# A change to a kernel

A Trainium2 kernel in raw Bass. Each change is traced through the code before it is run; then its result is given, and at the end why.

## The inputs

From the reference program:

~~~python
kernel_name = 'mk_macaron_d2_jaxref_r8_b60e42'
~~~

The reference program's inputs, by name, type and shape:

~~~text
L0_attn_x: float32 [16, 256, 128]
L0_attn_w_qkv: float32 [6, 128, 384]
L0_attn_w_out: float32 [6, 128, 128]
L0_attn_b_out: float32 [6, 128]
L0_attn_gamma: float32 [6, 128]
L0_attn_beta: float32 [6, 128]
L0_ffn_gate_w: float32 [8, 128]
L0_ffn_w_gate: float32 [8, 64, 128]
L0_ffn_w_up: float32 [8, 64, 128]
L0_ffn_w_down: float32 [8, 128, 64]
L1_attn_W_in: float32 [128, 512]
L1_attn_conv_k: float32 [4, 1, 256]
L1_attn_conv_b: float32 [256]
L1_attn_W_xproj: float32 [256, 48]
L1_attn_W_dt: float32 [16, 256]
L1_attn_b_dt: float32 [256]
L1_attn_A_log: float32 [256, 16]
L1_attn_D: float32 [256]
L1_attn_W_out: float32 [256, 128]
L1_ffn_wqkv: float32 [2, 128, 1536]
L1_ffn_q_scale: float32 [2, 64]
L1_ffn_k_scale: float32 [2, 64]
L1_ffn_wo: float32 [2, 512, 128]
L1_ffn_ln_g: float32 [2, 128]
L1_ffn_ln_b: float32 [2, 128]
L1_ffn_w1: float32 [2, 128, 682]
L1_ffn_b1: float32 [2, 682]
L1_ffn_w2: float32 [2, 341, 128]
L1_ffn_b2: float32 [2, 128]
~~~

## The kernel

This version passes the check below. Parts that the changes do not touch are left out, as marked.

~~~python
from contextlib import ExitStack
import numpy as np
import concourse.bass as bass
from concourse import mybir
FP32 = mybir.dt.float32
BF16 = mybir.dt.bfloat16
ALU = mybir.AluOpType
ACT = mybir.ActivationFunctionType
AX = mybir.AxisListType
P = 128
SEQS, SEQ_LEN, DIM = 16, 256, 128
TOKENS = SEQS * SEQ_LEN
# ... lines 13 to 21 left out
    def sem(self, name):
        if name not in self.sems:
            self.sems[name] = self.stack.enter_context(self.nc.semaphore(name))
        return self.sems[name]
# ... lines 26 to 32 left out
def load_stage(k):
    nc, dram = k.nc, k.dram
    k.psum = k.stack.enter_context(nc.psum_tensor("psum", [P, 8, 512], FP32))
# ... lines 36 to 78 left out
def settle(eng, sem, value):
    eng.wait_ge(sem, value)
    eng.nop(nofuse=True)
# ... lines 82 to 93 left out
def norm_statistics(k, dve, b, t, tile):
    nc = k.nc
    for j in range(b.tiles):
        last = nc.vector.bn_stats(b.stats[:, j, :], tile(j))
    last.then_inc(b.stats_done, 1)
    settle(dve, b.stats_done, t + 1)
    for j in range(b.tiles):
        last = nc.vector.bn_aggr(b.mv[:, j, :], b.stats[:, j, :])
    last.then_inc(b.mean_done, 1)
    dve.wait_ge(b.mean_done, t + 1)
    nc.vector.tensor_scalar(b.var_eps[:], b.mv[:, :, 1], EPS, None, ALU.add).then_inc(b.var_ready, 1)
# ... lines 105 to 107 left out
def norm_apply(k, dve, b, t, out, tile, done):
    dve.wait_ge(b.rstd_ready, t + 1)
    for j in range(b.tiles):
        last = k.nc.vector.tensor_scalar(out(j), tile(j), b.mv[:, j, 0:1], b.rstd[:, j:j + 1],
                                         ALU.subtract, ALU.mult)
    last.then_inc(*done)
def moe_stage(k, name):
# ... lines 115 to 119 left out
    W = GT * P
    C = MOE_CHUNKS
    with ExitStack() as mem:
# ... lines 123 to 222 left out
        def row_statistics(dve, t, u):
# ... lines 224 to 226 left out
            settle(dve, front, FRONT * t + 1)
# ... lines 228 to 231 left out
            nc.vector.tensor_scalar(var_eps[:, u, :], mv[:, u, :, 1], EPS, None, ALU.add).then_inc(var_ready, 1)
        def normalize(dve, t, u):
            dve.wait_ge(rstd_ready, t + 1)
            for j in range(GT):
                last = nc.vector.tensor_scalar(h[:, u, j, :], x[:, bass.ts(GT * t + j, 1), :], mv[:, u, j, 0:1],
                                               rstd[:, u, j:j + 1], ALU.subtract, ALU.mult)
            last.then_inc(h_ready, 1)
        def choose(dve, t, u):
# ... lines 240 to 247 left out
            nc.vector.tensor_tensor(ranked[:, u], is_top[:, u], rank[:], ALU.mult).then_inc(front, 1)
# ... lines 249 to 254 left out
            nc.vector.tensor_scalar(rw[:, u, :], tanh[:, u, :], 0.5, 0.5, ALU.mult, ALU.add).then_inc(front, 1)
            dve.wait_ge(front, FRONT * t + 6)
            for j in range(GT):
                last = nc.vector.tensor_scalar(hs[:, u, j, :], h[:, u, j, :], rw[:, u, j:j + 1], None, ALU.mult)
            last.then_inc(hs_ready, 1)
        def hidden(dve, t, u, c):
            s = c % 2
            dve.wait_ge(silu_ready, C * t + c + 1)
            nc.vector.tensor_tensor(su[:, s, :], silu[:, s, :], slot(s, 1), ALU.mult).then_inc(su_ready, 1)
            dve.wait_ge(su_ready, C * t + c + 1)
            nc.vector.tensor_tensor(hid[:, s, :], su[:, s, :], slot(s, 2), ALU.mult).then_inc(hid_ready, 1)
        def dve_work(dve, t, u, n, un):
# ... lines 267 to 275 left out
            if t is not None:
                dve.wait_ge(out_ready, t + 1)
                nc.vector.scalar_tensor_tensor(tiles(x, t), bank(u).rearrange("p (j f) -> p j f", f=DIM), 0.5,
                                               tiles(x, t), ALU.mult, ALU.add)
        def act_work(act, t, u, n, un):
            for c in range(C):
# ... lines 282 to 284 left out
                if n is not None and c == 1:
                    act.wait_ge(hT_in_psum, n + 1)
                    nc.scalar.activation(hT[:, un, :], bank(un), ACT.Copy).then_inc(hT_ready, 1)
                if n is not None and c == 2:
                    act.wait_ge(top_ready, n + 1)
                    nc.scalar.activation(tanh[:, un, :], top[:, un, :], ACT.Tanh, scale=0.5).then_inc(tanh_ready, 1)
            if n is not None:
                act.wait_ge(hsT_in_psum, n + 1)
                nc.scalar.activation(hsT[:, un, :], bank(un), ACT.Copy)
                nc.scalar.activation(maskT[:, un, :], mask_bank[0:EXPERTS, :], ACT.Copy).then_inc(hsT_ready, 1)
# ... lines 295 to 312 left out
def linear_attention_stage(k, name="lin"):
# ... lines 314 to 316 left out
    T = SEQ_LEN // P
# ... lines 318 to 320 left out
    gamma, beta, bias = k.const["lin_gamma"], k.const["lin_beta"], k.const["lin_bias"]
    w_dram = k.dram["lin_w"]
    with ExitStack() as mem:
# ... lines 324 to 327 left out
        hT = sb("hT", [P, S, SEQ_LEN])
        neg_max = sb("neg_max", [P, S, 1 + T])
        expq_T = sb("expq_T", [P, S, SEQ_LEN])
# ... lines 331 to 363 left out
        def q_ps(s): return psum[:, s, 0:SEQ_LEN]
        def k_ps(s): return psum[:, s, SEQ_LEN:2 * SEQ_LEN]
        def F_ps(s): return psum[:, s, 0:P]
        def out_ps(s): return psum[:, s, SEQ_LEN:2 * SEQ_LEN]
        def tr_ps(s): return psum[:, 4 + s, 0:SEQ_LEN]
# ... lines 369 to 455 left out
        def dve_scale_q(dve, l, g, s):
# ... lines 457 to 460 left out
            for j in range(T):
                last = nc.vector.tensor_scalar(expq[:, s, j, :], tr_ps(s)[:, j * P:(j + 1) * P],
                                               inv[:, s, 1 + j:2 + j], None, ALU.mult)
            last.then_inc(expq_ready, 1)
        def dve_scale_M(dve, l, g, s):
            dve.wait_ge(MT_in_psum, unit(l, g, s) + 1)
            nc.vector.tensor_scalar(MT[:, s, :], MT_ps(s), inv[:, s, 0:1], None, ALU.mult).then_inc(MT_ready, 1)
        def dve_work(dve, l, p, g, nxt):
# ... lines 469 to 479 left out
            for s in range(S):
# ... lines 481 to 483 left out
                nc.vector.tensor_tensor(rows, out_ps(s).rearrange("p (j f) -> p j f", f=DIM), rows,
                                        ALU.add).then_inc(y_ready, 1)
        def act_front(act, l, g, before=None):
            for s in range(S):
                settle(act, hT_in_psum, unit(l, g, s) + 1)
                if before is not None:
                    settle(act, out_in_psum, unit(*before, s) + 1)
                nc.scalar.activation(hT[:, s, :], tr_ps(s), ACT.Identity, bias=beta[:, bass.ts(l, 1)],
                                     scale=gamma[:, bass.ts(l, 1)]).then_inc(hT_ready, 1)
        def act_exp(act, l, g, s):
            act.wait_ge(max_ready, unit(l, g, s) + 1)
            nc.scalar.activation(expq_T[:, s, :], q_ps(s), ACT.Exp, bias=neg_max[:, s, 0:1],
                                 accum_out=sums[:, s, 0:1])
            for j in range(T):
                last = nc.scalar.activation(expk[:, s, j, :], k_ps(s)[:, j * P:(j + 1) * P], ACT.Exp,
                                            bias=neg_max[:, s, 1 + j:2 + j], accum_out=sums[:, s, 1 + j:2 + j])
            last.then_inc(exp_ready, 1)
        def act_G(act, l, g, s):
            act.wait_ge(G_in_psum, unit(l, g, s) + 1)
            nc.scalar.activation(G[:, s, :], G_ps(s), ACT.Copy).then_inc(G_ready, 1)
        def act_F(act, l, g, s):
            act.wait_ge(F_in_psum, unit(l, g, s) + 1)
            nc.scalar.activation(F[:, s, :], F_ps(s), ACT.Copy).then_inc(F_ready, 1)
# ... lines 507 to 516 left out
        def pool_front(pool, l, g):
            norm_rstd(k, pool, inner, GROUPS * l + g)
            pool.wait_ge(h_ready, GROUPS * l + g + 1)
            for s in range(S):
                rows = y[:, bass.ts(S * g + s, T), :]
                nc.gpsimd.tensor_tensor(rows, rows, bias[:, bass.ts(l, 1), :].broadcast_to([P, T, DIM]),
                                        ALU.add).then_inc(bias_added, 1)
# ... lines 524 to 526 left out
        with nc.Block() as block:
# ... lines 528 to 530 left out
                    sp.dma_start(w[:, p, :], w_dram[p]).then_inc(w_loaded[p], 16)
                with sp.Fori(0, LAYERS // 2 - 1) as i:
                    for p in range(2):
                        sp.wait_ge(out_in_psum, SEQS * (2 * i + p + 1))
                        sp.dma_start(w[:, p, :], w_dram[bass.ts(2 * i + p + 2, 1)].rearrange("a p n -> p (a n)"))\
                          .then_inc(w_loaded[p], 16)
            @block.tensor
            def _(pe):
                run(pe, pe_work, pe_front)
            @block.vector
            def _(dve):
                with dve.Fori(0, GROUPS // 2) as i:
                    def x_tile(b):
                        return lambda j: x[:, bass.ts(S * T * (2 * i + b) + j, 1), :]
                    for b in range(2):
                        norm_statistics(k, dve, outer[b], i, x_tile(b))
                    for b in range(2):
                        norm_apply(k, dve, outer[b], i, lambda j: y_tile(2 * i + b, j), x_tile(b), (y_ready, S))
                run(dve, dve_work, dve_front)
                dve.wait_ge(y_ready, SEQS * (LAYERS + 1))
                with dve.Fori(0, GROUPS) as g:
                    rows = bass.ts(g, S * T)
                    nc.vector.tensor_tensor(x[:, rows, :], x[:, rows, :], y[:, rows, :], ALU.add)
            @block.scalar
            def _(act):
                run(act, act_work, act_front)
            @block.gpsimd
            def _(pool):
                with pool.Fori(0, GROUPS // 2) as i:
                    for b in range(2):
                        norm_rstd(k, pool, outer[b], i)
                run(pool, pool_work, pool_front)
SSM_INNER, SSM_STATE, SSM_RANK, SSM_TAPS = 256, 16, 16, 4
def state_space_stage(k, name="ssm"):
    nc, psum, x = k.nc, k.psum, k.x
    GT = 4
    GROUPS = TILES // GT
    W = GT * P
    GS = W // SEQ_LEN
    C = SSM_INNER // P
    N = SSM_STATE
    PAD = SSM_TAPS - 1
    DEPTH = 4
    GATE_AT, OUT_AT = 3, 4
    LAG = 2
    w_in, w_x, w_dt, w_out = k.const["ssm_win"], k.const["ssm_wx"], k.const["ssm_wdt"], k.const["ssm_wout"]
    taps, conv_b, b_dt, skip = k.const["ssm_taps"], k.const["ssm_convb"], k.const["ssm_bdt"], k.const["ssm_d"]
    a_log, pick = k.const["ssm_alog"], k.const["ssm_pick"]
    with ExitStack() as mem:
        def sb(n, shape, dtype=FP32):
            return k.sbuf(f"{name}_{n}", shape, dtype, mem)
        A = sb("A", [P, C, N])
        h = sb("h", [P, GT, P])
        hT = sb("hT", [P, W])
        padded = sb("padded", [P, C, GS, PAD + SEQ_LEN])
        conv = sb("conv", [P, C, GS, SEQ_LEN])
        u_act = sb("u_act", [P, 2, C, W])
        z_act = sb("z_act", [P, 2, C, W])
        bc = sb("bc", [P, 2, W], BF16)
        high = sb("high", [P, W], BF16)
        rest = sb("rest", [P, W])
        dt_low = sb("dt_low", [SSM_RANK, W])
        soft = sb("soft", [P, C, W])
        soft_pos = sb("soft_pos", [P, C, W])
        dt = sb("dt", [P, 2, C, W])
        dtu = sb("dtu", [P, 2, C, W])
        decay = sb("decay", [P, DEPTH, C * GS, SEQ_LEN])
        drive = sb("drive", [P, DEPTH, C, W])
        state = sb("state", [P, DEPTH, C, W])
        c_row = sb("c_row", [P, DEPTH, W])
        read = sb("read", [P, DEPTH, C, W])
        gated = sb("gated", [P, C, W])
        norm = add_norm_buffers(k, f"{name}_norm", f"{name}_norm", GT, mem)
        A_exp_ready = k.sem(f"{name}_A_exp_ready")
        A_ready = k.sem(f"{name}_A_ready")
        starts_zero = k.sem(f"{name}_starts_zero")
        padding_zero = k.sem(f"{name}_padding_zero")
        h_ready = k.sem(f"{name}_h_ready")
        hT_in_psum = k.sem(f"{name}_hT_in_psum")
        hT_ready = k.sem(f"{name}_hT_ready")
        xin_in_psum = k.sem(f"{name}_xin_in_psum")
        xin_ready = k.sem(f"{name}_xin_ready")
        z_in_psum = k.sem(f"{name}_z_in_psum")
        conv_steps = k.sem(f"{name}_conv_steps")
        u_ready = k.sem(f"{name}_u_ready")
        xdbl_in_psum = k.sem(f"{name}_xdbl_in_psum")
        split_steps = k.sem(f"{name}_split_steps")
        bc_ready = k.sem(f"{name}_bc_ready")
        dt_in_psum = k.sem(f"{name}_dt_in_psum")
        soft_steps = k.sem(f"{name}_soft_steps")
        soft_ready = k.sem(f"{name}_soft_ready")
        dt_ready = k.sem(f"{name}_dt_ready")
        dtu_ready = k.sem(f"{name}_dtu_ready")
        rows_in_psum = k.sem(f"{name}_rows_in_psum")
        decay_ready = k.sem(f"{name}_decay_ready")
        c_ready = k.sem(f"{name}_c_ready")
        drive_ready = k.sem(f"{name}_drive_ready")
        state_ready = k.sem(f"{name}_state_ready")
        read_ready = k.sem(f"{name}_read_ready")
        y_added = k.sem(f"{name}_y_added")
        y_left = k.sem(f"{name}_y_left")
        gated_ready = k.sem(f"{name}_gated_ready")
        out_in_psum = k.sem(f"{name}_out_in_psum")
        x_done = k.sem(f"{name}_x_done")
        def b_bank(n): return psum[:, n % 2, :]
        def c_bank(n): return psum[:, 2 + n % 2, :]
        def y_bank(c): return psum[:, 4 + c, :]
        FA, FB = psum[:, 6, :], psum[:, 7, :]
        def run(eng, work, first, front, last):
            for n in range(N):
                front(eng, n, 0, 0)
            first(eng)
            work(eng, 0, 0, 1, None)
            work(eng, 1, 1, 2, 0)
            with eng.Fori(1, GROUPS // 2 - 1) as i:
                work(eng, 2 * i, 0, 2 * i + 1, 2 * i - 1)
                work(eng, 2 * i + 1, 1, 2 * i + 2, 2 * i)
            work(eng, GROUPS - 2, 0, GROUPS - 1, GROUPS - 3)
            work(eng, GROUPS - 1, 1, None, GROUPS - 2)
            last(eng)
        def ahead(t, u, nxt, m):
            return (t, u, m) if m < N else (nxt, 1 - u, m - N)
        def pe_front(pe, n, t, u, prev=None):
            if n == 3:
                pe.wait_ge(h_ready, t + 1)
                for j in range(GT):
                    last = nc.tensor.transpose(FB[:, j * P:(j + 1) * P], h[:, j, :], k.ident[:])
                last.then_inc(hT_in_psum, 1)
            if n == 4:
                pe.wait_ge(hT_ready, t + 1)
                if prev is not None:
                    pe.wait_ge(x_done, prev + 1)
                for c, bank in enumerate((FA, FB)):
                    last = nc.tensor.matmul(bank, w_in[:, c * P:(c + 1) * P], hT[:], start=True, stop=True)
                last.then_inc(xin_in_psum, 1)
            if n == 5:
                pe.wait_ge(xin_ready, t + 1)
                for c, bank in enumerate((FA, FB)):
                    last = nc.tensor.matmul(bank, w_in[:, (C + c) * P:(C + c + 1) * P], hT[:], start=True, stop=True)
                last.then_inc(z_in_psum, 1)
            if n == 9:
                pe.wait_ge(u_ready, t + 1)
                for c in range(C):
# ... lines 674 to 680 stand in the diff
        def rows(t, u, n):
            nc.tensor.matmul(b_bank(n), pick[:, n, :], bc[:, u, :], start=True, stop=True)
            nc.tensor.matmul(c_bank(n), pick[:, N + n, :], bc[:, u, :], start=True, stop=True).then_inc(rows_in_psum, 1)
        def pe_rows_ahead(pe, t, u, nxt, n):
            g, v, m = ahead(t, u, nxt, n + 2)
            if g is not None:
# ... lines 687 to 693 stand in the diff
            if n == 0 and before is not None:
                pe.wait_ge(y_left, before + 1)
            for c in range(C):
                last = nc.tensor.matmul(y_bank(c), k.ident[:], read[:, n % DEPTH, c, :],
                                        start=(n == 0), stop=(n == N - 1))
            last.then_inc(y_added, 1)
        def pe_out(pe, t):
            pe.wait_ge(gated_ready, t + 1)
            for j in range(GT):
                for c in range(C):
                    last = nc.tensor.matmul(FA[:, j * P:(j + 1) * P], gated[:, c, j * P:(j + 1) * P],
# ... lines 705 to 711 stand in the diff
            for n in range(N):
                pe_rows_ahead(pe, t, u, nxt, n)
                if n >= LAG:
                    accumulate(pe, t, n - LAG, prev)
                elif prev is not None:
                    accumulate(pe, prev, N + n - LAG, None)
                if n == OUT_AT and prev is not None:
                    pe_out(pe, prev)
                if nxt is not None:
                    pe_front(pe, n, nxt, 1 - u, prev)
        def pe_last(pe):
            for n in range(N - LAG, N):
                accumulate(pe, GROUPS - 1, n, None)
            pe_out(pe, GROUPS - 1)
        def dve_front(dve, n, t, u):
            def tile(j): return x[:, bass.ts(GT * t + j, 1), :]
            if n == 2:
# ... lines 729 to 752 stand in the diff
                nc.vector.tensor_copy(high[96:P, :], rest[96:P, :]).then_inc(split_steps, 1)
                nc.vector.tensor_copy(bc[64:96, u, :], rest[64:96, :])
                dve.wait_ge(split_steps, 3 * t + 3)
                nc.vector.tensor_tensor(bc[96:P, u, :], rest[96:P, :], high[96:P, :], ALU.subtract).then_inc(bc_ready, 1)
# ... lines 757 to 764 stand in the diff
                last = nc.vector.scalar_tensor_tensor(gated[:, c, :], u_act[:, u, c, :], skip[:, c:c + 1],
                                                      y_bank(c), ALU.mult, ALU.add)
            last.then_inc(y_left, 1)
        def pool_gate(pool, t, u):
            settle(pool, y_left, t + 1)
            nc.gpsimd.tensor_tensor(gated[:], gated[:], z_act[:, u], ALU.mult).then_inc(gated_ready, 1)
        def dve_out(dve, t):
            dve.wait_ge(out_in_psum, t + 1)
            group = x[:, bass.ts(t, GT), :]
            nc.vector.tensor_tensor(group, FA.rearrange("p (j f) -> p j f", f=DIM), group, ALU.add).then_inc(x_done, 1)
        def dve_drive(dve, t, u, n):
            if n == 0:
                dve.wait_ge(dtu_ready, t + 1)
            dve.wait_ge(rows_in_psum, N * t + n + 1)
            dve.wait_ge(state_ready, N * t + n + 1)
            nc.vector.tensor_tensor(drive[:, n % DEPTH], dtu[:, u],
                                    psum[:, n % 2:n % 2 + 1, :].broadcast_to([P, C, W]), ALU.mult).then_inc(drive_ready, 1)
        def dve_scan(dve, t, n):
            idx = N * t + n
            dve.wait_ge(drive_ready, idx + 1)
            dve.wait_ge(decay_ready, idx + 1)
            dve.wait_ge(read_ready, idx + 1)
            nc.vector.tensor_tensor_scan(state[:, n % DEPTH].rearrange("p c w -> p (c w)"),
                                         decay[:, n % DEPTH].rearrange("p s l -> p (s l)"),
                                         drive[:, n % DEPTH].rearrange("p c w -> p (c w)"), 0.0, ALU.mult, ALU.add)\
              .then_inc(state_ready, 1)
        def dve_first(dve):
            dve_drive(dve, 0, 0, 0)
        def dve_work(dve, t, u, nxt, prev):
            for n in range(N):
                g, v, m = ahead(t, u, nxt, n + 1)
                if g is not None:
                    dve_drive(dve, g, v, m)
                dve_scan(dve, t, n)
                if prev is not None:
                    if n == 2:
                        dve_gate(dve, prev, 1 - u)
                    if n == OUT_AT:
                        dve_out(dve, prev)
                if nxt is not None:
                    dve_front(dve, n, nxt, 1 - u)
        def dve_last(dve):
            dve_gate(dve, GROUPS - 1, 1)
            dve_out(dve, GROUPS - 1)
        def act_front(act, n, t, u):
            if n == 3:
                act.wait_ge(hT_in_psum, t + 1)
                nc.scalar.activation(hT[:], FB, ACT.Copy).then_inc(hT_ready, 1)
            if n == 4:
                act.wait_ge(xin_in_psum, t + 1)
                for c, bank in enumerate((FA, FB)):
# ... lines 816 to 827 stand in the diff
                    nc.scalar.activation(soft_pos[:, c, :], bank, ACT.Relu, bias=b_dt[:, c:c + 1])
                    last = nc.scalar.activation(soft[:, c, :], bank, ACT.Abs, bias=b_dt[:, c:c + 1])
                last.then_inc(soft_steps, 1)
            if n == 12:
                act.wait_ge(soft_steps, 2 * t + 1)
                nc.scalar.activation(soft[:], soft[:], ACT.Exp, scale=-1.0).then_inc(soft_steps, 1)
                act.wait_ge(soft_steps, 2 * t + 2)
                nc.scalar.activation(soft[:], soft[:], ACT.Ln, bias=1.0).then_inc(soft_ready, 1)
        def act_decay(act, t, u, n):
            if n == 0:
                act.wait_ge(dt_ready, t + 1)
            act.wait_ge(state_ready, N * t + n + 1)
            for c in range(C):
                last = nc.scalar.activation(decay[:, n % DEPTH, GS * c:GS * (c + 1), 1:SEQ_LEN],
                                            dt[:, u, c, :].rearrange("p (q l) -> p q l", l=SEQ_LEN)[:, :, 1:SEQ_LEN],
                                            ACT.Exp, scale=A[:, c, n:n + 1])
            last.then_inc(decay_ready, 1)
        def act_first(act):
            act.wait_ge(starts_zero, 1)
            act_decay(act, 0, 0, 0)
        def act_work(act, t, u, nxt, prev):
            for n in range(N):
                act.wait_ge(rows_in_psum, N * t + n + 1)
                act.wait_ge(read_ready, N * t + n + 1)
                nc.scalar.activation(c_row[:, n % DEPTH, :], c_bank(n), ACT.Copy).then_inc(c_ready, 1)
                g, v, m = ahead(t, u, nxt, n + 1)
                if g is not None:
                    act_decay(act, g, v, m)
                if nxt is not None:
                    act_front(act, n, nxt, 1 - u)
# ... lines 858 to 863 stand in the diff
                pool.wait_ge(state_ready, DEPTH + N * t + n + 1)
                pool.wait_ge(c_ready, N * t + n + 1)
                settle(pool, y_added, N * t + n + 1)
                nc.gpsimd.tensor_tensor(read[:, s], state[:, s],
                                        c_row[:, s:s + 1, :].broadcast_to([P, C, W]), ALU.mult).then_inc(read_ready, 1)
                if n == GATE_AT and prev is not None:
                    pool_gate(pool, prev, 1 - u)
                if nxt is not None:
                    pool_front(pool, n, nxt, 1 - u)
        def pool_last(pool):
            pool_gate(pool, GROUPS - 1, 1)
        def nothing(eng, *step):
            pass
        with nc.Block() as block:
            @block.tensor
            def _(pe):
                pe.sem_inc(y_added, DEPTH)
                run(pe, pe_work, pe_first, pe_front, pe_last)
            @block.vector
            def _(dve):
                dve.sem_inc(state_ready, DEPTH)
                nc.vector.memset(padded[:], 0.0).then_inc(padding_zero, 1)
                nc.vector.memset(decay[:, :, :, 0:1], 0.0).then_inc(starts_zero, 1)
                dve.wait_ge(A_exp_ready, 1)
                nc.vector.tensor_scalar(A[:], A[:], -1.0, None, ALU.mult).then_inc(A_ready, 1)
                run(dve, dve_work, dve_first, dve_front, dve_last)
            @block.scalar
            def _(act):
                nc.scalar.activation(A[:], a_log[:], ACT.Exp).then_inc(A_exp_ready, 1)
                act.wait_ge(A_ready, 1)
                act.wait_ge(padding_zero, 1)
                run(act, act_work, act_first, act_front, nothing)
            @block.gpsimd
            def _(pool):
                pool.sem_inc(read_ready, DEPTH)
                run(pool, pool_work, nothing, pool_front, pool_last)
HEADS, HEAD_DIM, WINDOW = 8, 64, 64
INNER = HEADS * HEAD_DIM
HID_CHUNKS = 3
MASKED = -1e30
def local_attention_stage(k, name):
    nc, psum, x, y = k.nc, k.psum, k.x, k.y
    T = SEQ_LEN // P
    LAYERS = k.dram["loc_wa"].shape[0]
    HP = HEADS // 2
    HALF = HP // 2
    STEPS = 4
    QK = 2 * INNER
    GT = 4
    FGROUPS = TILES // GT
    GS = GT // T
    cos, sin, scale, scale_swapped = (k.const[f"loc_{n}"] for n in ("cos", "sin", "scale", "scale_swapped"))
    mask, ident_bf = k.const["loc_mask"], k.const["loc_ident"]
    ln_g, ln_b, b1, b2 = (k.const[f"loc_{n}"] for n in ("lng", "lnb", "b1", "b2"))
    with ExitStack() as mem:
        def sb(n, shape, dtype=FP32):
            return k.sbuf(f"{name}_{n}", shape, dtype, mem)
        rows_a = sb("rows_a", [P, 2, T, DIM])
        rows_f = sb("rows_f", [P, 2, GT, DIM])
        wa = sb("wa", [P, 3 * INNER + HP * DIM])
        w_qkv, w_o = wa[:, 0:3 * INNER], wa[:, 3 * INNER:].rearrange("p (c n) -> p c n", n=DIM)
        wf = sb("wf", [P, 2 * HID_CHUNKS * P + HID_CHUNKS * DIM])
        w_1 = wf[:, 0:2 * HID_CHUNKS * P].rearrange("p (c n) -> p c n", n=P)
        w_2 = wf[:, 2 * HID_CHUNKS * P:].rearrange("p (c n) -> p c n", n=DIM)
        rot_cos = sb("rot_cos", [P, LAYERS * T, 2, HEAD_DIM])
        rot_sin = sb("rot_sin", [P, LAYERS * T, 2, HEAD_DIM])
        hT = sb("hT", [P, SEQ_LEN])
        raw = sb("raw", [P, T, QK])
        square = sb("square", [P, T, QK])
        ss = sb("ss", [P, T, 2 * HEADS])
        ss_guard = sb("ss_guard", [P, T, 2 * HEADS])
        inv_norm = sb("inv_norm", [P, T, 2 * HEADS])
        by_sin = sb("by_sin", [P, T, QK])
        qk = sb("qk", [P, T, QK])
        qT = sb("qT", [P, 2, HP, SEQ_LEN])
        kT = sb("kT", [P, 2, HP, SEQ_LEN])
        v = sb("v", [P, 2, T, INNER])
        v_mid = sb("v_mid", [P, 2, INNER])
        top = sb("top", [P, STEPS, STEPS])
        total = sb("total", [P, STEPS, STEPS])
# ... lines 944 to 946 left out
        oT = sb("oT", [P, HP, SEQ_LEN])
# ... lines 948 to 953 left out
        def sem(n):
            return k.sem(f"loc_{n}")
# ... lines 956 to 974 left out
        HT = psum[:, 3, 0:SEQ_LEN]
        ATTN = psum[:, 3, SEQ_LEN:2 * SEQ_LEN]
# ... lines 977 to 1023 left out
        def scores(pe, l, t, u, half):
# ... lines 1025 to 1031 left out
            for c in range(HALF):
                for w in range(SEQ_LEN // WINDOW):
# ... lines 1034 to 1052 left out
        def weighted(pe, l, t, u, a):
# ... lines 1054 to 1059 left out
            for c in range(HALF):
                head = 2 * (HALF * half + c) + e
                d = slice(HEAD_DIM * head, HEAD_DIM * (head + 1))
                out = OT_BANK[HEAD_DIM * e:HEAD_DIM * (e + 1), c * SEQ_LEN:(c + 1) * SEQ_LEN]
# ... lines 1064 to 1125 left out
        def head_squares(dve, l, t, j):
            i = T * seq(l, t) + j
            dve.wait_ge(square_ready, i + 1)
            nc.vector.tensor_reduce(ss[:, j], by_head(square[:, j]), AX.X, ALU.add).then_inc(ss_ready, 1)
            dve.wait_ge(ss_ready, i + 1)
            nc.vector.tensor_scalar(ss_guard[:, j], ss[:, j], 1e-24, None, ALU.max).then_inc(guard_ready, 1)
        def times_cos(dve, l, t, j):
            dve.wait_ge(raw_ready, START + T * seq(l, t) + j + 1)
            nc.vector.tensor_tensor(heads(qk[:, j]), heads(raw[:, j]), table(rot_cos, l, j), ALU.mult)\
              .then_inc(by_cos_ready, 1)
        def rotated(dve, l, t, j):
# ... lines 1137 to 1139 left out
            nc.vector.tensor_tensor(qk[:, j], qk[:, j], by_sin[:, j], ALU.add).then_inc(sum_ready, 1)
        def unit_norm(dve, l, t, j):
# ... lines 1142 to 1144 left out
            nc.vector.tensor_tensor(by_head(qk[:, j]), by_head(qk[:, j]),
                                    inv_norm[:, j].unsqueeze(2).broadcast_to([P, 2 * HEADS, HEAD_DIM]),
                                    ALU.mult).then_inc(rot_ready, 1)
# ... lines 1148 to 1156 left out
        def row_totals(dve, l, t, a):
            idx = STEPS * seq(l, t) + a
            dve.wait_ge(exp_ready, idx + 1)
            nc.vector.tensor_reduce(total[:, a, :], by_row(prob[:, a]), AX.X, ALU.add).then_inc(total_ready, 1)
# ... lines 1161 to 1169 left out
        def dve_attention(dve, l, t, u, nxt, after, pair):
# ... lines 1171 to 1191 left out
            nc.vector.tensor_tensor(rows, ATTN.rearrange("p (j f) -> p j f", f=DIM), rows,
                                    ALU.add).then_inc(y_for_ffn, 1)
        def copy_hT(act, l, t):
            act.wait_ge(hT_in_psum, seq(l, t) + 1 + FREE)
            nc.scalar.activation(hT[:], HT, ACT.Copy).then_inc(hT_ready, 1)
        def copy_qk(act, l, t, j):
            i = T * seq(l, t) + j
            act.wait_ge(qk_in_psum, i + 1)
            nc.scalar.activation(raw[:, j], QK_BANKS.rearrange("p b n -> p (b n)"), ACT.Copy).then_inc(raw_ready, 1)
# ... lines 1201 to 1203 left out
        def copy_v(act, l, t, u, j):
            act.wait_ge(v_in_psum, T * seq(l, t) + j + 1)
            half = slice(64, P) if j == 0 else slice(0, 64)
            nc.scalar.activation(v_mid[half, u, :], V_BANK[half, :], ACT.Copy)
            nc.scalar.activation(v[:, u, j, :], V_BANK, ACT.Copy).then_inc(v_ready, 1)
        def copy_qkT(act, l, t, u, j, b):
            act.wait_ge(qkT_in_psum, 2 * (T * seq(l, t) + j) + b + 1)
            dst = (qT, kT)[b]
            nc.scalar.activation(dst[:, u, :, j * P:(j + 1) * P],
                                 QK_BANKS[:, b, :].rearrange("p (c n) -> p c n", n=P), ACT.Copy).then_inc(qkT_ready, 1)
# ... lines 1214 to 1216 left out
        def copy_prob_T(act, l, t, a):
            act.wait_ge(prob_T_in_psum, STEPS * seq(l, t) + a + 1)
            nc.scalar.activation(prob_T[:, a % 2, :], PT_BANK, ACT.Copy).then_inc(prob_T_ready, 1)
        def copy_oT(act, l, t, half):
            act.wait_ge(oT_in_psum, STEPS * seq(l, t) + 2 * half + 2)
            nc.scalar.activation(oT[:, HALF * half:HALF * (half + 1), :],
                                 OT_BANK.rearrange("p (c n) -> p c n", n=SEQ_LEN), ACT.Copy).then_inc(oT_ready, 1)
# ... lines 1224 to 1268 left out
        def times_sin(pool, l, t, j):
            settle(pool, raw_ready, START + T * seq(l, t) + j + 1)
            H = HEAD_DIM // 2
            lo, hi = slice(0, H), slice(H, HEAD_DIM)
            nc.gpsimd.tensor_tensor(heads(by_sin[:, j])[:, :, :, lo], heads(raw[:, j])[:, :, :, hi],
                                    table(rot_sin, l, j, lo), ALU.mult)
            nc.gpsimd.tensor_tensor(heads(by_sin[:, j])[:, :, :, hi], heads(raw[:, j])[:, :, :, lo],
                                    table(rot_sin, l, j, hi), ALU.mult).then_inc(by_sin_ready, 1)
        def divide(pool, l, t, a):
            pool.wait_ge(inv_total_ready, STEPS * seq(l, t) + a + 1)
            nc.gpsimd.tensor_tensor(by_row(prob[:, a]), by_row(prob[:, a]),
                                    inv_total[:, a, :].unsqueeze(2).broadcast_to([P, STEPS, P]),
                                    ALU.mult).then_inc(prob_ready, 1)
# ... lines 1282 to 1301 left out
        C = HID_CHUNKS
# ... lines 1303 to 1335 left out
        def dve_ffn(dve, l, g, u, n, un, pair):
            if n is not None:
                dve_ffn_statistics(dve, l, n, un, pair)
            for c in range(C):
                dve.wait_ge(gelu_ready, C * group(l, g) + c + 1)
                nc.vector.scalar_tensor_tensor(hid[:, c, :], a_bank(c), b1[:, bass.ts(2 * C * l + c, 1)],
                                               gelu[:, c, :], ALU.add, ALU.mult).then_inc(hid_ready, 1)
# ... lines 1343 to 1347 left out
            nc.vector.tensor_tensor(rows, F_OUT.rearrange("p (j f) -> p j f", f=DIM), rows,
                                    ALU.add).then_inc(y_for_attn, GS)
        def act_ffn_front(act, l, n, un, bank):
            settle(act, fhT_in_psum, group(l, n) + 1)
            nc.scalar.activation(fhT[:, un, :], bank, ACT.Identity, bias=ln_b[:, bass.ts(l, 1)],
                                 scale=ln_g[:, bass.ts(l, 1)]).then_inc(fhT_ready, 1)
        def act_ffn(act, l, g, u, n, un, pair):
            for c in range(C):
                settle(act, up_done, C * group(l, g) + c + 1)
                nc.scalar.activation(gelu[:, c, :], g_bank(c), ACT.Gelu,
                                     bias=b1[:, bass.ts(2 * C * l + C + c, 1)]).then_inc(gelu_ready, 1)
            if n is not None:
                act_ffn_front(act, l, n, un, F_HT)
        def pool_ffn_front(pool, l, n, un, pair):
            norm_rstd(k, pool, inner, group(l, n))
            settle(pool, sh_for_ffn[un], 48 * (FGROUPS // 2 * l + pair + 1))
            rows = y[:, bass.ts(n, GT), :]
            nc.gpsimd.tensor_tensor(rows, rows, b2[:, bass.ts(l, 1), :].broadcast_to([P, GT, DIM]),
                                    ALU.add).then_inc(bias_added, 1)
# ... lines 1367 to 1369 left out
        def shift_rows(sp, dst, tile, n, done):
            src = y[:, bass.ts(tile, n), :]
            H = DIM // 2
            sp.dma_start(dst[:, :, 0:H], src[:, :, 0:H]).then_inc(done, 16)
            sp.dma_start(dst[1:P, :, H:DIM], src[0:P - 1, :, H:DIM]).then_inc(done, 16)
            sp.dma_start(dst[0:1, 1::2, H:DIM], src[P - 1:P, 0::2, H:DIM]).then_inc(done, 16)
        with nc.Block() as block:
# ... lines 1377 to 1399 left out
            def _(pe):
# ... lines 1401 to 1403 left out
                with pe.Fori(0, LAYERS) as l:
# ... lines 1405 to 1407 left out
                    settle(pe, wf_loaded, 16 * (l + 1))
                    run_ffn(pe, l, pe_ffn)
            @block.vector
            def _(dve):
# ... lines 1412 to 1415 left out
                for l in range(LAYERS):
                    for tab, const, by in ((rot_cos, cos, scale), (rot_sin, sin, scale_swapped)):
                        nc.vector.tensor_tensor(tab[:, T * l:T * (l + 1)], const[:],
                                                by[:, l:l + 1].broadcast_to([P, T, 2, HEAD_DIM]),
                                                ALU.mult).then_inc(tables_steps, 1)
# ... lines 1421 to 1432 left out
                with dve.Fori(0, TILES // (2 * GT)) as g:
                    rows = bass.ts(g, 2 * GT)
                    nc.vector.scalar_tensor_tensor(x[:, rows, :], y[:, rows, :], 0.5, x[:, rows, :],
                                                   ALU.mult, ALU.add)
# ... lines 1437 to 1468 left out
def build(nc, dram, stages):
    with ExitStack() as stack:
# ... lines 1471 to 1475 left out
        for i, s in enumerate(stages):
# ... lines 1477 to 1479 left out
            done.add(kind)
# ... lines 1481 to 1484 left out
def shape_constants():
# ... lines 1486 to 1496 left out
    pos = np.arange(SEQ_LEN, dtype=f)
    angle = pos[:, None] * inv_freq[None, :]
    base = (half + f(0.4 * HEAD_DIM)) / f(1.4 * HEAD_DIM)
    stretch = base[None, :] ** ((pos - SEQ_LEN // 2) / f(WINDOW // 2))[:, None]
    both = np.stack([8 * stretch, 1 / stretch], axis=1)
    cos, sin = np.cos(angle)[:, None] * both, np.sin(angle)[:, None] * both
    def by_tile(v):
        return v.reshape(SEQ_LEN // P, P, 2, HEAD_DIM).swapaxes(0, 1).astype(f)
# ... lines 1505 to 1507 left out
    own, before, never = j <= i, j >= i, np.zeros((WINDOW, WINDOW), bool)
# ... lines 1509 to 1514 left out
def layouts(i):
# ... lines 1516 to 1532 left out
    low, rows = wx[:, :SSM_RANK], wx[:, SSM_RANK:]
# ... lines 1534 to 1557 left out
    scale = np.stack([i["L1_ffn_q_scale"], i["L1_ffn_k_scale"]], axis=1)
    a["c_loc_scale"] = np.broadcast_to(scale, (P,) + scale.shape)
    a["c_loc_scale_swapped"] = np.broadcast_to(np.roll(scale, HEAD_DIM // 2, axis=-1), (P,) + scale.shape)
# ... lines 1561 to 1570 left out
def kernel(**inputs):
# ... lines 1572 to 1576 left out
    return out.transpose(1, 0, 2).reshape(SEQS, SEQ_LEN, DIM)
~~~

## The check

Each version is built for the chip and then run in the instruction-level simulator with its race detector on. The run must end, and the outputs must be finite and agree with the reference within bounds. A version can fail by a data race, a semaphore race, a deadlock, NaN or inf, wrong values, a read of memory that it has not written, or a refusal by the build. The simulator fills memory that was never written with NaN and refuses most reads of bytes that still belong to an earlier tile. The race detector takes semaphore waits and drains, with what follows from them, as order. Queue order serves between TensorE's matmuls and transposes, except in the row-tile case below; on another engine it does not order a compute instruction's write after an earlier compute instruction's read, whatever the distance. It also counts as data races, when nothing orders them, two engines on one PSUM bank and 32-partition quadrant, reads included; two matmuls from different row tiles of one tiling mode into one bank and quadrant; and two Pool instructions in which different Q7 cores both read or both write the same 16 partitions, the cores being counted from each operand's start partition. A wait on an engine's compute instruction covers its earlier compute instructions. Most reads of SBUF or PSUM bytes last written under another tensor's name are refused, padding included.

## Change 1, to the kernel above

~~~diff
--- before.py
+++ after.py
@@ -674,7 +674,7 @@
                     last = nc.tensor.matmul(FA, w_x[:, c, :], u_act[:, u, c, :], start=(c == 0), stop=(c == C - 1))
                 last.then_inc(xdbl_in_psum, 1)
             if n == 11:
-                pe.wait_ge(bc_ready, t + 1)
+                pe.wait_ge(bc_ready, 2 * (t + 1))
                 for c, bank in enumerate((FA, FB)):
                     last = nc.tensor.matmul(bank, w_dt[:, c * P:(c + 1) * P], dt_low[:], start=True, stop=True)
                 last.then_inc(dt_in_psum, 1)
@@ -687,7 +687,7 @@
                 pe.wait_ge(drive_ready, N * t + n + 1)
                 pe.wait_ge(c_ready, N * t + n + 1)
                 if m == 0:
-                    pe.wait_ge(bc_ready, g + 1)
+                    pe.wait_ge(bc_ready, 2 * (g + 1))
                 rows(g, v, m)
         def accumulate(pe, t, n, before):
             pe.wait_ge(read_ready, DEPTH + N * t + n + 1)
@@ -705,7 +705,7 @@
                                             w_out[:, c, :], start=(c == 0), stop=(c == C - 1))
             last.then_inc(out_in_psum, 1)
         def pe_first(pe):
-            pe.wait_ge(bc_ready, 1)
+            pe.wait_ge(bc_ready, 2)
             rows(0, 0, 0)
             rows(0, 0, 1)
         def pe_work(pe, t, u, nxt, prev):
@@ -729,24 +729,16 @@
                 norm_statistics(k, dve, norm, t, tile)
             if n == 3:
                 norm_apply(k, dve, norm, t, lambda j: h[:, j:j + 1, :], tile, (h_ready, 1))
-            if 5 <= n < 5 + SSM_TAPS:
+            if 5 < n < 5 + SSM_TAPS:
                 tap = n - 5
-                if tap == 0:
-                    dve.wait_ge(xin_ready, t + 1)
                 for c in range(C):
-                    src = padded[:, c, :, tap:tap + SEQ_LEN]
-                    if tap == 0:
-                        nc.vector.tensor_scalar(conv[:, c], src, taps[:, c, 0:1], conv_b[:, c:c + 1],
-                                                ALU.mult, ALU.add).then_inc(conv_steps, 1)
-                    else:
-                        dve.wait_ge(conv_steps, C * SSM_TAPS * t + C * (tap - 1) + c + 1)
-                        nc.vector.scalar_tensor_tensor(conv[:, c], src, taps[:, c, tap:tap + 1], conv[:, c],
-                                                       ALU.mult, ALU.add).then_inc(conv_steps, 1)
+                    dve.wait_ge(conv_steps, C * SSM_TAPS * t + C * (tap - 1) + c + 1)
+                    nc.vector.scalar_tensor_tensor(conv[:, c], padded[:, c, :, tap:tap + SEQ_LEN],
+                                                   taps[:, c, tap:tap + 1], conv[:, c],
+                                                   ALU.mult, ALU.add).then_inc(conv_steps, 1)
             if n == 10:
                 dve.wait_ge(xdbl_in_psum, t + 1)
                 nc.vector.tensor_copy(high[64:P, :], FA[64:P, :]).then_inc(split_steps, 1)
-                nc.vector.tensor_copy(dt_low[:], FA[0:SSM_RANK, :])
-                nc.vector.tensor_copy(bc[0:64, u, :], FA[0:64, :])
                 dve.wait_ge(split_steps, 3 * t + 1)
                 nc.vector.tensor_tensor(rest[64:P, :], FA[64:P, :], high[64:P, :], ALU.subtract).then_inc(split_steps, 1)
                 dve.wait_ge(split_steps, 3 * t + 2)
@@ -757,8 +749,6 @@
             if n == 13:
                 dve.wait_ge(soft_ready, t + 1)
                 nc.vector.tensor_tensor(dt[:, u], soft[:], soft_pos[:], ALU.add).then_inc(dt_ready, 1)
-                dve.wait_ge(dt_ready, t + 1)
-                nc.vector.tensor_tensor(dtu[:, u], dt[:, u], u_act[:, u], ALU.mult).then_inc(dtu_ready, 1)
         def dve_gate(dve, t, u):
             dve.wait_ge(y_added, DEPTH + N * (t + 1))
             for c in range(C):
@@ -816,12 +806,20 @@
                     last = nc.scalar.activation(padded[:, c, :, PAD:PAD + SEQ_LEN],
                                                 bank.rearrange("p (q l) -> p q l", l=SEQ_LEN), ACT.Copy)
                 last.then_inc(xin_ready, 1)
+                act.wait_ge(xin_ready, t + 1)
+                for c in range(C):
+                    nc.scalar.activation(conv[:, c], padded[:, c, :, 0:SEQ_LEN], ACT.Identity,
+                                         scale=taps[:, c, 0:1], bias=conv_b[:, c:c + 1]).then_inc(conv_steps, 1)
             if n == 8:
                 act.wait_ge(z_in_psum, t + 1)
                 for c, bank in enumerate((FA, FB)):
                     nc.scalar.activation(z_act[:, u, c, :], bank, ACT.Silu)
                 act.wait_ge(conv_steps, C * SSM_TAPS * (t + 1))
                 nc.scalar.activation(u_act[:, u], conv[:].rearrange("p c q l -> p c (q l)"), ACT.Silu).then_inc(u_ready, 1)
+            if n == 10:
+                act.wait_ge(xdbl_in_psum, t + 1)
+                nc.scalar.activation(dt_low[:], FA[0:SSM_RANK, :], ACT.Copy)
+                nc.scalar.activation(bc[0:64, u, :], FA[0:64, :], ACT.Copy).then_inc(bc_ready, 1)
             if n == 11:
                 act.wait_ge(dt_in_psum, t + 1)
                 for c, bank in enumerate((FA, FB)):
@@ -858,6 +856,9 @@
         def pool_front(pool, n, t, u):
             if n == 2:
                 norm_rstd(k, pool, norm, t)
+            if n == 13:
+                settle(pool, dt_ready, t + 1)
+                nc.gpsimd.tensor_tensor(dtu[:, u], dt[:, u], u_act[:, u], ALU.mult).then_inc(dtu_ready, 1)
         def pool_work(pool, t, u, nxt, prev):
             for n in range(N):
                 s = n % DEPTH
~~~

### Trace

**1. Hunks, in the diff's order.**
- PE n==11, `pe_rows_ahead` and `pe_first`: the `bc_ready` thresholds double to 2(t+1), 2(g+1) and 2.
- `dve_front`: tap 0 is removed with its wait `xin_ready >= t+1`. Taps 1 to 3 stay on `conv`, `padded` and `conv_steps`.
- DVE n==10: the copies of FA into `dt_low` and `bc[0:64]` leave.
- DVE n==13: the `dtu` product leaves with its wait on `dt_ready`.
- `act_front` n==4: a wait on its own `xin_ready`, then two activations write `conv[:, c]`, each incrementing `conv_steps`.
- `act_front` n==10 (new): it copies FA into `dt_low` and `bc[0:64]`, then increments `bc_ready`.
- `pool_front` n==13 (new): settle on `dt_ready`, product into `dtu`, `dtu_ready` increment.

**2. `bc_ready` with two producers.** Each group gives one increment from DVE (on `bc[96:P]`) and one from ACT (on `bc[0:64]`). Can ACT's increment for group t+1 stand in for DVE's of group t? ACT n==10 of t+1 waits `xdbl_in_psum >= t+2`. PE issues that matmul at n==9 of group t+1, after its n==11 wait `bc_ready >= 2*(t+1)` of group t. So at most two increments exist when 2 is awaited, four when 4 is, and 2·GROUPS at the end. Every wait needs all of them, which makes it unambiguous.

**3. FA shared by ACT and DVE at n==10.** ACT reads partitions 0–15 and 0–63, quadrants 0 and 1. DVE reads 64–127, quadrants 2 and 3. The Trainium skill's PSUM page says different quadrants of one bank may be accessed at the same time. The next write of FA is the `w_dt` matmul, behind 2(t+1), which covers both engines' reads.

**4. `dt_low` and `bc[0:64]`.** ACT writes `dt_low` from partition 0, 16 rows, fp32, and `bc` as bf16 in SBUF; ScalarE may read PSUM and write SBUF. PE reads `dt_low` behind `bc_ready`, whose ACT increment sits on the later of the two copies. The overwrite in group t+1 follows `xdbl_in_psum >= t+2`, which covers the earlier PE read of `dt_low`. `bc[:, u]` was last read by `rows` of group t-2, finished in PE's queue before the front of t at n==9. Ordered.

**5. `dtu` on Pool.** It reads `dt` after `settle(pool, dt_ready, t + 1)`. `u_act` came from ACT n==8, and DVE waited `soft_ready` (a later ACT instruction) before incrementing `dt_ready`, so that write is covered. DVE's drives of group t-2, which read the same `dtu` slot, precede that DVE increment. `dve_drive` n==0 waits `dtu_ready >= t+1`. The overwrites of `dt` and `u_act` two groups later lie behind DVE work that follows this wait. One Pool instruction starts each operand at partition 0, so each core keeps its own partitions.

**6. Could the new waits form a cycle?** Pool n==13 waits on DVE n==13, which needs `soft_ready` from ACT n==12, `dt_in_psum` from PE n==11, and `bc_ready` from ACT and DVE n==10. DVE first needs `dtu_ready` for the next group at n==15 (m==0). DVE's scan at n==14 awaits `read_ready` 15 with 4 preloaded, so 11 reads, already issued by Pool. ACT n==10 needs PE n==9, which needs ACT n==8. No cycle.

**7. `padded` and the removed `xin_ready` wait.** ACT's tap 0 waits its own `xin_ready >= t+1`, so both channels of `padded` have landed. DVE tap 1 waits `conv_steps >= 8t+1`, whose first increment of the group comes after that. The zero padding is covered by ACT's `padding_zero` wait at its start. The next overwrite of `padded` follows ACT's n==8 wait `conv_steps >= 8(t+1)`.

**8. `conv` overwritten by ACT at t+1, n==4.** Its earlier reader is ACT's own Silu at n==8, and queue order does not suffice there. The Silu raises `u_ready`; PE waits on it and raises `xdbl_in_psum`; ACT waits on that at n==10. The read is therefore done before the next write.

**9. `conv_steps` inside a group.** With C=2 and SSM_TAPS=4, ACT gives two increments and DVE six, 8 in all. DVE's waits are tap 1: c0 at 8t+1, c1 at 8t+2; tap 2: 8t+3, 8t+4; tap 3: 8t+5, 8t+6. At first glance 8t+2 means both tap 0 results exist. Is that still so?

Take t=0. ACT's c0 finishes: the value is 1. DVE's `conv_steps >= 1` opens, it computes tap 1 on `conv[:, 0]`, and its increment takes the value to 2. DVE's next wait, `conv_steps >= 2`, is then met by {ACT c0, DVE tap 1 c0}, while ACT's c1 activation may still be writing `conv[:, 1]`. On another schedule {ACT c0, ACT c1} meets it. Two different increment sets satisfy one wait. In the removed code all increments came from DVE in a fixed order, so the count named its producers.

**10. Does something else order ACT c1 before DVE tap 1 c1?** In the steady loop, DVE n==6 runs `dve_scan(t, 6)` first, which waits `decay_ready >= N*t+7`. ACT produces that decay at its n==5, after its front n==4, so the wait covers ACT c1. For groups 1 onward the order closes.

For t=0, `run` does `for n in range(N): front(eng, n, 0, 0)` with no work interleaved. DVE passes n==3 (`norm_apply`, `h_ready`) and goes straight to n==6, with only the `conv_steps` waits. ACT's next signals before n==8 are only `xin_ready`, raised before c0, and the two `conv_steps` increments. PE's n==5 returns nothing to DVE before n==10. Nothing orders ACT c1 against DVE's tap 1 c0 increment.

Timing gives no shelter. ACT c1 and DVE tap 1 c0 each cover 512 fp32 elements and both start around the end of ACT c0.

**11. Consequence and ranking.** The unordered increments make the wait at 2 ambiguous in the first group. The same hole lets DVE read and write `conv[:, 1]` unordered with ACT's write, which is a data race as its consequence. The wait is reached before that access, so the semaphore race is expected first, with a data race as the next possibility. The other moves hold; the forecast is a failure on `conv_steps` at t=0.

Verdict before the run: it fails with a semaphore race (chance of passing: 6 in 100).

### Result

The version failed with a semaphore race.

~~~text
SemaphoreRace: DVE (I-8825) waits for semaphore $224 ssm_conv_steps >= 2, which can be met by Activation (I-9978) (incremented it to 2) and also by DVE (I-8823) (incremented it to 3): on hardware the wait may pass after either.
~~~

## Trying a fix

Steps 9 and 10 found it: in `ssm_conv_steps >= 2`, DVE I-8825 is tap 1 on channel 1, I-9978 is ACT's second tap 0, I-8823 DVE's tap 1 on channel 0. Tap 1 must await both ACT increments before adding any; `bc_ready` waits already count every producer.

~~~diff
--- before.py
+++ after.py
@@ -733,5 +733,5 @@
                 tap = n - 5
                 for c in range(C):
-                    dve.wait_ge(conv_steps, C * SSM_TAPS * t + C * (tap - 1) + c + 1)
+                    dve.wait_ge(conv_steps, C * SSM_TAPS * t + max(C, C * (tap - 1) + c + 1))
                     nc.vector.scalar_tensor_tensor(conv[:, c], padded[:, c, :, tap:tap + SEQ_LEN],
                                                    taps[:, c, tap:tap + 1], conv[:, c],
~~~

Tap 1 now waits for 8t+2 on both channels. DVE's first increment therefore follows both ACT increments, so it cannot stand in for either when the second wait asks for 8t+2 again. Taps 2 and 3 keep 8t+3 to 8t+6, and the total stays 8. ACT's increments need nothing from DVE's taps of that group, so no cycle arises. The remaining risk is a fault elsewhere in the moved work, hidden until now. Chance of passing: 88 in 100.

The patched version passed the check.

The run confirms that no wait on `conv_steps` is ambiguous any more and that the other moved work passes along with it; the patched version was not run on a chip, and no hunk was tested alone. The patch cures the fault. It gives up, in the first group, the overlap of DVE's tap 1 on channel 0 with ACT's tap 0 on channel 1. "Must" in the cause is too strong. With the first wait left at `8t+1`, tap 1 on channel 1 could instead wait for `8t+3`: only both ACT increments and DVE's own on channel 0 together reach that value, so that wait would name all its producers and keep the overlap. That variant was not run.

## Why change 1 failed

The rule is the message's: one wait that either of two unordered increments can meet names neither.

The values on a chip could be wrong: the engines run in parallel and synchronize only through semaphores, as the Trainium skill's architecture page states, so DVE may update `conv[:, 1]` before ACT's tap 0 is in place. That outcome was not run.

The trace in hindsight. Steps 9 and 10 decided it: step 9 found the second set of increments, and step 10 rightly limited the hole to the first group. The data race that step 11 names as a consequence was not reported; the patched version rules it out, since tap 1 now waits for both activations. Step 2's clearance of the two producers on `bc_ready` holds: the patched version keeps that shared semaphore and passes.

To carry over. When part of a chain moves to another engine and keeps incrementing the same semaphore, list for each wait every set of increments that can reach its value, and check the prologue as well, where the main loop's other waits are absent.
